# Cluster-sorted selective state-space scan with a normalised top-two mixture of experts

A Trainium2 kernel in raw Bass, and a series of changes to it. Each change is traced through the code, then its result is given.

Each engine runs its own instruction stream inside one block, and explicit semaphores order everything between them. After normalisation and routing, the scan runs as 64 units, eight chunks of 512 tokens times eight groups of 32 channels: ScalarE writes exponentials into a ring of four slots, VectorE scans them, GpSimd multiplies most of the results by the output coefficients, and the PE folds and transposes the sums. The same loops carry 71 expert tiles of 128 slots, whose token rows GpSimd gathers through `tab` and which the PE multiplies by weights held in SBUF. GpSimd adds expert tiles and scan results into `out` with indirect accumulating DMAs, all counted by the semaphore `added`. Counts such as `sum_done`, `y1_done`, `ya_done`, `gate_done` and `ye_done` guard the reuse of ring slots, PSUM banks and staging buffers.

## The inputs

The reference program's inputs, by name, type and shape:

~~~text
L0_attn_x: float32 [2, 2048, 256]
L0_attn_means: float32 [8, 256]
L0_attn_prompt_weight: float32 [16, 256]
L0_attn_x_proj_weight: float32 [64, 256]
L0_attn_dt_projs_weight: float32 [256, 32]
L0_attn_dt_projs_bias: float32 [256]
L0_attn_A_logs: float32 [256, 16]
L0_attn_Ds: float32 [256]
L0_ffn_w_gate: float32 [256, 8]
L0_ffn_w1: float32 [8, 256, 512]
L0_ffn_w3: float32 [8, 256, 512]
L0_ffn_w2: float32 [8, 512, 256]
~~~

## The kernel

This version passes the check below. Parts that the changes do not touch are left out, as marked.

~~~python
from contextlib import ExitStack
import concourse.bass as bass
from concourse import mybir
F32 = mybir.dt.float32
U32 = mybir.dt.uint32
I32 = mybir.dt.int32
ALU = mybir.AluOpType
ACT = mybir.ActivationFunctionType
AX = mybir.AxisListType.X
P = 128
BATCH, LEN, D = 2, 2048, 256
TOK = BATCH * LEN
NT = TOK // P
KC = D // P
NB = 8
NS, DTR = 16, 32
NX = DTR + 2 * NS
E, H = 8, 512
HC = H // P
ROWW = D + 1
FT = (2 * TOK) // P + E - 1
FTP = FT + 1
CH = 512
NCH = TOK // CH
CPB = LEN // CH
TPC = CH // P
DG = 32
G = D // DG
NH = 4
RING = 4
UNITS = NCH * G
REST = UNITS + 2
SINGLE = 3
SHARED = (3, 4, 6, 7)
SCAN_UNITS = {3: (0, 1), 6: (2, 3)}
XR, XT, YE = 6, 4, 3
CONST_LOADS, CONST2_LOADS = 5, 8
GRP = 8
NGRP = 2 * NT // GRP
HOT = 3
EARLY = 2
EPS_LN, EPS_NORM = 1e-5, 1e-12
BIG = 3.0e38
def program(nc, x_in, means_in, prompt_in, xproj_in, dtw_in, dtb_in, alog_in, ds_in, gate_in, w1_in, w3_in, w2_in, out):
    with ExitStack() as ctx:
        def sb(name, shape, dt=F32):
            return ctx.enter_context(nc.sbuf_tensor(name, shape, dt))
        def sem(name):
            return ctx.enter_context(nc.semaphore(name))
        def dram(name, shape):
            return nc.dram_tensor(name, shape, F32, kind="Internal").ap()
# ... lines 52 to 59 left out
        w1 = sb("w1", [P, E * KC * H])
        w3 = sb("w3", [P, E * KC * H])
        oh_b = [w3[:, h * GRP * 2 * FTP:(h + 1) * GRP * 2 * FTP].rearrange("p (t a j) -> p t a j", t=GRP, a=2)
                for h in range(HOT)]
        oh_a = [w3[:, 3456 + h * GRP * P:3456 + (h + 1) * GRP * P].rearrange("p (t j) -> p t j", t=GRP) for h in range(HOT)]
        spare = w3[:, 6528:7040]
        iota128 = spare[:, 0:P]
        low = spare[:, 128:192]
        high = spare[:, 192:256]
        whole = spare[:, 256:320].bitcast(I32)
        posf2 = spare[:, 320:384]
        prf = spare[:, 384:448].rearrange("p (a t) -> p a t", a=2)
        idp1 = spare[:, 448:480]
# ... lines 73 to 82 left out
        fold = sb("fold", [P, DG])
        skip = sb("skip", [P, D])
        dcol = sb("dcol", [P, KC])
        y1 = sb("y1", [P, P])
        tab = sb("tab", [P, FTP, 2])
        etab = sb("etab", [1, FTP], I32)
        pool = sb("pool", [P, 5128])
        xr = [pool[:, at:at + D] for at in (0, 256, 3072, 3328, 4352, 4608)]
        xt = [pool[:, at:at + D] for at in (512, 768, 3584, 3840)]
        sg = pool[:, 1024:2048].rearrange("p (s c) -> p s c", s=2)
        ht = pool[:, 2048:2560]
        ye = [pool[:, at:at + D] for at in (2560, 2816, 4096)]
        flat = ring[:, :, :, :].rearrange("p a b c -> p (a b c)")
        def prep_buffers(v, el1, osort):
            return dict(xsr=v[:, 0:TPC * (D + 1)].rearrange("p (t c) -> p t c", c=D + 1),
                        xd=v[:, 2056:2056 + CH // 2], el=[v[:, 2568:3080], el1],
                        dd=[v[:, 3080 + 1024 * h:4104 + 1024 * h].rearrange("p (k c) -> p k c", k=2) for h in range(KC)],
                        osort=osort)
        osort = [sb("osort0", [NB, CH])[:, :], sb("osort1", [NB, CH])[:, :]]
# ... lines 102 to 116 left out
        def cut(n, parts=P):
            r = room[0] if room[0][1] + n <= room[0][2] else room[1]
            a = r[1]
            r[1] += n
            assert r[1] <= r[2]
            return r[0][0:parts, a:a + n]
# ... lines 123 to 157 left out
        off = cut(NB)
        tli = cut(NB)
        posf = cut(NT)
        jt = cut(FTP, 1)
        ge = cut(FTP * NB, 1).rearrange("p (j k) -> p j k", k=NB)
        etf = cut(FTP, 1)
        lo2 = cut(BATCH * NB, NB).rearrange("p (b k) -> p b k", b=BATCH)
        lo1 = cut(BATCH, NB)
        hi1 = cut(BATCH, NB)
        c512 = cut(NCH, NB)
        mnat = nat[0:NB, 0:D]
        mnrm = nat[0:NB, D:2 * D]
        mjunk = nat[0:NB, 2 * D:3 * D]
# ... lines 171 to 177 left out
        def ps(name, cols):
            return ctx.enter_context(nc.psum_tensor(name, [P, cols], F32))
# ... lines 180 to 198 left out
        S = {n: sem(n) for n in names}
# ... lines 200 to 202 left out
        block = ctx.enter_context(nc.Block())
        def apart(eng):
            eng.sem_inc(S["passed"], 1)
        def shared(u):
            return u % G in SHARED and u != UNITS - 1
        def shares_by(u):
            return sum(shared(v) for v in range(u + 1))
        def x_turned(j):
            return py if j == 0 else pt if j <= REST else pb
        def experts_by(u):
            return max(0, u)
        LAST_SCANS = UNITS
        def scans_by(u):
            c, g = u // G, u % G
            return 0 if c == 0 else (c - 1) * TPC + sum(len(SCAN_UNITS[k]) for k in SCAN_UNITS if k <= g)
        def unit_of_expert(j):
            return min(j + 1, UNITS - 1)
        def landed_expert(j):
            return 16 * (1 + j + 1 + scans_by(unit_of_expert(j)) + (TPC if j > LAST_SCANS else 0))
        def landed_scan(c, n):
            u = (c + 1) * G + next(k for k in SCAN_UNITS if n in SCAN_UNITS[k])
            return 16 * (1 + experts_by(u - 1) + c * TPC + n + 1)
        @block.sync
        def _(sp):
# ... lines 227 to 229 left out
            with sp.Fori(1, NCH // 2) as i:
                for h in range(2):
                    sp.wait_ge(x_sem[h], 16 * i)
                    apart(sp)
                    sp.dma_start(xin[:, bass.ds(8 * i + 4 * h, TPC), :],
                                 x_v[bass.ds(2 * i + h, 1), :, :, :].rearrange("o p j d -> (o p) j d")).then_inc(x_sem[h], 16)
            def load_up(e, w, src):
                sp.dma_start(w[:, e * KC * H:(e + 1) * KC * H].rearrange("p (k h) -> p k h", k=KC),
                             src[e].rearrange("(k p) h -> p k h", p=P)).then_inc(S["w1_in" if w is w1 else f"w_in{e}"], 16)
            acc_v = out[0:TOK, :].rearrange("(q j p) d -> q p j d", p=P, j=TPC)
            for q in range(NCH):
                sp.wait_ge(x_sem[q % 2], 16 * (q // 2 + 1))
                sp.dma_start(acc_v[q], xin[:, TPC * q:TPC * q + TPC, :]).then_inc(S["acc_put"], 16)
            for e in range(E):
                load_up(e, w1, w1_in)
# ... lines 245 to 251 left out
            def load_sorted(c):
                sp.wait_ge(S[f"xs_put{c // CPB}"], 16 * NT // BATCH)
                if c >= 2:
                    sp.wait_ge(S["pr_tr"], c - 1)
                    sp.wait_ge(S["pr_ids"], c - 1)
                sp.dma_start(prep[c % 2]["xsr"], xs_v[c]).then_inc(S[f"xs_in{c % 2}"], 16)
            def store_dd(c):
                for h in range(KC):
                    sp.wait_ge(S["pr_du"], KC * c + h + 1)
                    sp.dma_start(dd_d[D * c + P * h:D * c + P * h + P, :],
                                 prep[c % 2]["dd"][h].rearrange("p k c -> p (k c)")).then_inc(S[f"dd_put{c % 2}{h}"], 16)
            def store_bc(c):
                sp.wait_ge(S["pr_xd"], c + 1)
                for n in range(2):
                    sp.dma_start(bc_d[c][:, CH // 2 * n:CH // 2 * n + CH // 2],
                                 prep[c % 2]["xd"][NX * n + DTR:NX * n + NX, :]).then_inc(S[f"bc_put{c % 2}"], 16)
            def load_dd(u):
                if u >= 2:
                    sp.wait_ge(S["exp_done"], u - 1)
                    sp.wait_ge(S["du_put"], u - 1)
                for q in range(P // DG):
                    sp.dma_start(dd[DG * q:DG * q + DG, u % 2, :, :].rearrange("p k c -> p (k c)"),
                                 dd_d[u * DG:u * DG + DG, :]).then_inc(dd_in[u % 2], 16)
            def load_bc(c, q):
                for r in range(2):
                    n = r * NS + NH * q
                    src = bc_d[c:c + 1, n:n + NH, :].rearrange("o n c -> o (n c)").to_broadcast([DG, NH * CH])
                    sp.dma_start(bc[DG * q:DG * q + DG, c % 2, r, :, :], src).then_inc(S["bc_in"], 16)
            def load_down(e):
                sp.dma_start(w2[:, e * HC * D:(e + 1) * HC * D].rearrange("p (k d) -> p k d", k=HC),
                             w2_in[e].rearrange("(k p) d -> p k d", p=P)).then_inc(S[f"w_in{e}"], 16)
            def count_landed(e):
                sp.wait_ge(S[f"w_in{e}"], 32)
                sp.sem_inc(S["w_landed"], 1)
            load_sorted(0)
            sp.wait_ge(S["acc_put"], 16 * NCH)
            sp.wait_ge(S["ln_rows0"], NT // 2)
# ... lines 289 to 323 left out
            for u in range(UNITS):
# ... lines 325 to 338 left out
                if g == 4 and c + 1 < NCH:
                    if c:
                        sp.wait_ge(S["hc_done"], G * c)
                        sp.wait_ge(S["hd_done"], len(SHARED) * c)
                    sp.wait_ge(S["bc_in"], 128 * (c + 1))
                if g >= 4 and c + 1 < NCH:
                    load_bc(c + 1, g - 4)
        @block.gpsimd
        def _(po):
# ... lines 348 to 351 left out
            po.affine_select(out=ident[:, :], in_=ident[:, :], compare_op=ALU.not_equal, fill=1.0, base=0,
                             pattern=[[-1, P]], channel_multiplier=1).then_inc(S["pool_const"], 1)
            for q in range(P // DG):
                po.affine_select(out=fold[:, :], in_=fold[:, :], compare_op=ALU.not_equal, fill=1.0, base=-DG * q,
                                 pattern=[[-1, DG]], channel_multiplier=1).then_inc(S["pool_step"], 1)
                po.wait_ge(S["pool_step"], 4 + q)
            po.affine_select(out=tri, in_=tri, compare_op=ALU.is_gt, fill=0.0, base=0,
                             pattern=[[1, P]], channel_multiplier=-1).then_inc(S["pool_const"], 1)
            po.iota(row_u.bitcast(I32)[:, :, D:D + 1], [[P, NT], [0, 1]], base=0, channel_multiplier=1).then_inc(S["pool_const"], 1)
            po.iota(iota128, [[1, P]], base=0, channel_multiplier=0, allow_small_or_imprecise_dtypes=True).then_inc(S["pool_const"], 1)
            po.iota(idp1, [[P, NT]], base=1, channel_multiplier=1, allow_small_or_imprecise_dtypes=True).then_inc(S["pool_const"], 1)
            po.iota(padid, [[0, 1]], base=TOK + 1, channel_multiplier=1, allow_small_or_imprecise_dtypes=True).then_inc(S["pool_const"], 1)
            po.iota(km8, [[1, NB]], base=-NB, channel_multiplier=0, allow_small_or_imprecise_dtypes=True).then_inc(S["pool_const"], 1)
            po.iota(jt, [[1, FTP]], base=0, channel_multiplier=0, allow_small_or_imprecise_dtypes=True).then_inc(S["pool_const"], 1)
            po.iota(c512, [[CH, NCH]], base=0, channel_multiplier=0, allow_small_or_imprecise_dtypes=True).then_inc(S["pool_const"], 1)
            po.iota(iota512[:, :], [[1, CH]], base=0, channel_multiplier=0, allow_small_or_imprecise_dtypes=True).then_inc(S["pool_const"], 1)
            def scatter(dst, index, t, done):
                po.indirect_dma_start(dst[:, :], bass.IndirectOffsetOnAxis(ap=index[:, t:t + 1], axis=0),
                                      row[:, t, 0:dst.shape[1]], None).then_inc(done, 16)
            for i in range(NCH // 2):
                po.wait_ge(S["ln_stats"], i + 1)
# ... lines 373 to 376 left out
            po.wait_ge(S["pad_ready"], 1)
            po.dma_start(out[TOK:TOK + P, :], pad).then_inc(S["added"], 16)
            po.wait_ge(S["pos_ready"], 1)
            po.wait_ge(S["ln_rows0"], NT // 2)
            po.wait_ge(S["pool_const"], 3)
            for t in range(NT):
                scatter(xs_d, pos_a, t, S[f"xs_put{t // (NT // BATCH)}"])
            def gather(j):
                if j >= XR:
                    po.wait_ge(S["xtr_done"], j - XR + 1)
                po.indirect_dma_start(xr[j % XR], None, xn_d[:, :],
                                      bass.IndirectOffsetOnAxis(ap=tab.bitcast(U32)[:, j, 0:1], axis=0)).then_inc(xr_in[j % XR], 16)
            def add_expert(j):
                po.wait_ge(S["ye_done"], j + 2)
                po.wait_ge(S["added"], landed_expert(j) - 16)
                po.indirect_dma_start(out[:, :], bass.IndirectOffsetOnAxis(ap=tab.bitcast(U32)[:, j, 0:1], axis=0),
                                      ye[j % YE], None, compute_op=ALU.add).then_inc(S["added"], 16)
            def add_scan(c, n, after):
                po.wait_ge(S["ya_done"], G * (c + 1))
                po.wait_ge(S["added"], after)
                po.indirect_dma_start(out[:, :], bass.IndirectOffsetOnAxis(ap=ids[:, TPC * c + n:TPC * c + n + 1], axis=0),
                                      ya[c % 2][:, n, :], None, compute_op=ALU.add).then_inc(S["added"], 16)
            def multiply(u, states):
                r = ring[:, u % RING, states, :].rearrange("p n c -> p (n c)")
                return po.tensor_tensor(r, r, bc[:, u // G % 2, 1, states, :].rearrange("p n c -> p (n c)"), ALU.mult)
# ... lines 402 to 412 left out
            for u in range(UNITS):
# ... lines 414 to 424 left out
                    done = multiply(u, slice(split, NH - 1 if shared(u) else NH))
                elif split < NH // 2:
                    done = multiply(u, slice(split, NH // 2))
                done.then_inc(S["hc_done"], 1)
                if j >= 0:
                    add_expert(j)
            for j in range(UNITS - 1, FT):
                if j + XR < FT:
                    gather(j + XR)
                add_expert(j)
                if j == LAST_SCANS:
                    for n in range(TPC):
                        add_scan(NCH - 1, n, landed_expert(j))
            po.wait_ge(S["added"], landed_expert(FT - 1))
        @block.scalar
        def _(ac):
            for group, name in ((((mnat, means_in), (pnat, prompt_in), (xpnat, xproj_in),
                                  (dtnat, dtw_in.rearrange("(k p) r -> p k r", p=P)),
                                  (wg[:, :, NB:2 * NB], gate_in.rearrange("(k p) e -> p k e", p=P))), "const_in"),
# ... lines 444 to 449 left out
                for dst, src in group:
                    ac.dma_start(dst, src).then_inc(S[name], 16)
            ac.wait_ge(S["const_in"], 16 * CONST_LOADS)
            ac.wait_ge(S["norm_sq"], 1)
# ... lines 454 to 462 left out
            ac.wait_ge(S["dve_const"], 1)
            ac.copy(cpT[:, DTR + NS:NX], py[0:NB, 0:NS]).then_inc(S["cp_ready"], 1)
            def deviation(i):
                ac.wait_ge(S["ln_var"], i + 1)
                ac.activation(sd, rt, ACT.Sqrt).then_inc(S["ln_sd"], 1)
            deviation(0)
            for q in range(NCH):
# ... lines 470 to 472 left out
                for k, src in enumerate((fa[q % 2], fb[q % 2])):
                    ac.copy(xnT[:, q % 2, k, :], src[:, :]).then_inc(S["ln_ev"], 1)
                if q % 2 == 0 and q + 2 < NCH:
                    deviation(q // 2 + 1)
                ac.wait_ge(S["ln_mm"], q + 3)
                ac.copy(lgT, pt[:, 0:P]).then_inc(S["ln_lgt"], 1)
            ac.wait_ge(S["sqrt_v"], 1)
            ac.activation(rn, var, ACT.Sqrt, scale=float(D)).then_inc(S["sqrt_done"], 1)
            ac.preload_act_table_set("natural_log_exp_and_others")
            ac.wait_ge(S["gap_ready"], 1)
# ... lines 483 to 485 left out
            def take_u(c):
                ac.wait_ge(S["pr_tr"], c + 1)
                if c >= 3:
                    ac.wait_ge(S["pr_x"], c - 2)
                    ac.wait_ge(S["pr_du"], KC * (c - 2))
                for k in range(KC):
                    ac.copy(ut[c % 3][:, k, :], rows_ps[c % 2][k]).then_inc(S["pr_ut"], 1)
            def take_x(c):
                xd = prep[c % 2]["xd"]
                ac.wait_ge(S["pr_x"], c + 1)
                if c >= 2:
                    ac.wait_ge(S[f"bc_put{c % 2}"], 32 * (c // 2))
                    for h in range(KC):
                        ac.wait_ge(S[f"pr_dp{h}"], c - 1)
                ac.copy(xd, x_ps[c % 2]).then_inc(S["pr_xd"], 1)
            def softplus_abs(c):
                for h in range(KC):
                    ac.wait_ge(S[f"pr_dp{h}"], c + 1)
                    if c >= 2:
                        ac.wait_ge(S["pr_de"], KC * (c - 2) + h + 1)
                    ac.activation(prep[c % 2]["el"][h], delta_ps[h][:, :], ACT.Abs, bias=dtb[:, h:h + 1]).then_inc(S["pr_ab"], 1)
            def softplus_exp(c):
                for h in range(KC):
                    e = prep[c % 2]["el"][h]
                    ac.wait_ge(S["pr_ab"], KC * c + h + 1)
                    ac.activation(e, e, ACT.Exp, scale=-1.0).then_inc(S["pr_ex"], 1)
            def softplus_ln(c):
                for h in range(KC):
                    e = prep[c % 2]["el"][h]
                    ac.wait_ge(S["pr_ex"], KC * c + h + 1)
                    ac.activation(e, e, ACT.Ln, bias=1.0).then_inc(S["pr_ln"], 1)
            def exps(u):
                ac.wait_ge(dd_in[u % 2], 64 * (u // 2 + 1))
                if u == 0:
                    ac.wait_ge(S["pr_tr"], NCH)
                    ac.wait_ge(S["pr_ids"], NCH)
                    ac.wait_ge(S["pr_du"], KC * (NCH - 2))
                elif u == 1:
                    ac.wait_ge(S["pr_du"], KC * NCH)
                    ac.wait_ge(S["bc_put1"], 32 * NCH // 2)
                    ac.wait_ge(S["dd_put10"], 16 * NCH // 2)
                elif u == 2:
                    ac.wait_ge(S["dd_put11"], 16 * NCH // 2)
                if u >= RING:
                    ac.wait_ge(S["sum_done"], u - RING + 1)
                g = u % G
                for n in range(NH):
                    ins = ac.activation(ring[:, u % RING, n, :], dd[:, u % 2, 0, :], ACT.Exp,
                                        scale=aneg[:, NH * g + n:NH * g + n + 1])
                ins.then_inc(S["exp_done"], 1)
            def put_du(u):
                if u:
                    ac.wait_ge(S["dbu_done"], 2 * u)
                else:
                    ac.wait_ge(dd_in[0], 64)
                    ac.wait_ge(S["pr_re"], KC * NCH)
                ac.copy(pd[:, :], dd[:, u % 2, 1, :]).then_inc(S["du_put"], 1)
            def take_y(u):
                c, g = u // G, u % G
                ac.wait_ge(S["ytr_done"], u + 1)
                if u + 1 < UNITS:
                    ac.wait_ge(S["sum_done"], u + 2)
                if g == 0 and c >= 2:
                    ac.wait_ge(S["added"], landed_scan(c - 2, TPC - 1))
                ac.copy(ya[c % 2][:, :, DG * g:DG * g + DG], pz[:, 384:512].rearrange("p (j d) -> p j d", j=TPC)).then_inc(S["ya_done"], 1)
            def take_sum(u):
                ac.wait_ge(S["sum_done"], u + 1)
                if u:
                    ac.wait_ge(S["ytr_done"], u)
                ac.copy(y1[:, :], pz[:, 256:384]).then_inc(S["y1_done"], 1)
            def evac_xt(j):
                ac.wait_ge(S["xtr_done"], j + 1)
                if j == 2:
                    ac.wait_ge(S["dd_put00"], 16 * NCH // 2)
                ac.copy(xt[j % XT], x_turned(j)[:, 0:D]).then_inc(S["xt_done"], 1)
            def weigh(g):
                ac.wait_ge(S["oh_b_done"], g + 1)
                for t in range(GRP):
                    at = GRP * g + t
                    ins = ac.activation(oh_b[g % HOT][:, t, 1, :], oh_b[g % HOT][:, t, 1, :], ACT.Copy,
                                        scale=prf[:, at // NT, at % NT:at % NT + 1])
                ins.then_inc(S["oh_p_done"], 1)
# ... lines 568 to 585 left out
            def gate(j):
                ac.wait_ge(S["a_done"], j + 1)
                if j >= 2:
                    ac.wait_ge(S["htr_done"], j - 1)
                ac.activation(sg[:, j % 2, :], fa[j % 2][:, :], ACT.Silu).then_inc(S["gate_done"], 1)
            def evac_ht(j):
                ac.wait_ge(S["htr_done"], j + 1)
                if j == 0:
                    ac.wait_ge(S["bc_put0"], 32 * NCH // 2)
                ac.copy(ht, pt[:, :]).then_inc(S["ht_done"], 1)
            def evac_y(j):
                ac.wait_ge(S["w2_done"], j + 1)
                if j >= YE:
                    ac.wait_ge(S["added"], landed_expert(j - YE))
                elif j == 2:
                    ac.wait_ge(S["dd_put01"], 16 * NCH // 2)
                ac.activation(ye[j % YE], py[:, 0:D], ACT.Copy, scale=tab[:, j, 1:2]).then_inc(S["ye_done"], 1)
            ac.sem_inc(S["ye_done"], 1)
            put_du(0)
            exps(0)
            ac.preload_act_table_set("silu_and_others")
            gate(0)
            evac_xt(1)
            ac.preload_act_table_set("exp_and_others")
            exps(1)
            for j in range(1, FT):
# ... lines 612 to 621 left out
                evac_ht(j - 1)
                if first:
                    if j >= SINGLE:
                        gate(j + 1)
                    if u + 1 < UNITS:
                        ac.preload_act_table_set("exp_and_others")
                if 3 <= u < UNITS + 3:
                    take_y(u - 3)
                if 2 <= u < UNITS + 2:
                    take_sum(u - 2)
                ahead = j + 1 if j < SINGLE else j + 2
                if ahead < FT:
                    evac_xt(ahead)
                if u + 1 < UNITS:
                    exps(u + 1)
                evac_y(j - 1)
# ... lines 638 to 642 left out
        def _(ve):
            chained = [0]
            def link(ins, base=0):
                chained[0] += 1
                ins.then_inc(S["chain"], 1)
                ve.wait_ge(S["chain"], base + chained[0])
            ve.memset(wg[:, :, 2 * NB:DG], 0.0)
            ve.memset(pad, 0.0).then_inc(S["pad_ready"], 1)
# ... lines 651 to 654 left out
            ve.wait_ge(S["const_in"], 16 * CONST_LOADS)
            ve.tensor_tensor_reduce(mjunk, mnat, mnat, 1.0, 0.0, ALU.mult, ALU.add, msum).then_inc(S["norm_sq"], 1)
            ve.wait_ge(S["norm_sqrt"], 1)
            link(ve.tensor_scalar(mrec, mrec, EPS_NORM, None, ALU.max))
            link(ve.reciprocal(mrec, mrec))
            ve.tensor_scalar(mnrm, mnat, mrec, None, ALU.mult).then_inc(S["norm_ready"], 1)
            before_ln = chained[0]
            LN_LINKS = 7
            with ve.Fori(0, NCH // 2) as i:
# ... lines 664 to 675 left out
                ve.tensor_copy(mean[:, bass.ds(q8, 2 * TPC)], mv[:, :, 0])
                ve.tensor_scalar(rt, mv[:, :, 1], EPS_LN, None, ALU.add).then_inc(S["ln_var"], 1)
                ve.wait_ge(S["ln_var"], i + 1)
                ve.wait_ge(S["ln_sd"], i + 1)
# ... lines 680 to 693 left out
            ve.wait_ge(S["const2_in"], 16 * CONST2_LOADS)
            ve.wait_ge(S["pool_const"], 1)
            for k in range(KC):
                ve.tensor_scalar(skip[:, P * k:P * k + P], ident[:, :], dcol[:, k:k + 1], None, ALU.mult).then_inc(S["skip_ready"], 1)
            ve.wait_ge(S["ln_rows1"], NT // 2)
            def over_k(v):
                return v.rearrange("p (t o) -> p t o", o=1).to_broadcast([P, NT, NB])
            def over_t(v):
                return v.rearrange("p (o k) -> p o k", o=1).to_broadcast([P, NT, NB])
            def first_largest(src, top, onehot):
                link(ve.tensor_reduce(top, src, AX, ALU.max))
                link(ve.tensor_tensor(eq, src, over_k(top), ALU.is_equal))
                link(ve.tensor_tensor(eq, eq, over_t(km8), ALU.mult))
                link(ve.tensor_reduce(mn8, eq, AX, ALU.min))
                link(ve.tensor_tensor(onehot, over_t(km8), over_k(mn8), ALU.is_equal))
            ve.wait_ge(S["ln_back"], 1)
            ve.wait_ge(S["pool_const"], 10)
            link(ve.tensor_copy(lg, pb[:, :].rearrange("p (t c) -> p t c", c=DG)[:, :, 0:2 * NB]))
            ve.wait_ge(S["sqrt_done"], 1)
            link(ve.tensor_tensor(rn, rn, rstd, ALU.mult))
            link(ve.tensor_scalar(rn, rn, EPS_NORM, None, ALU.max))
            link(ve.reciprocal(rn, rn))
            link(ve.tensor_tensor(sc, lg[:, :, 0:NB], over_k(rn), ALU.mult))
# ... lines 717 to 722 left out
            def tiles_last(v, kind):
                return v[:, 0:half].rearrange("p (b k i) -> p b k i", **by_i) if kind == 0 else \
                    v[:, half:2 * half].rearrange("p (k i) -> p k i", k=NB)
            def running_sum(a):
                link(ve.tensor_tensor_scan(cs[:, a:a + half], ones[:, 0:half], cn[:, a:a + half], 0.0, ALU.mult, ALU.add))
                link(ve.tensor_tensor(ex[:, a:a + half], cs[:, a:a + half], cn[:, a:a + half], ALU.subtract))
# ... lines 729 to 776 left out
            def cluster_rows(c):
                if c >= 2:
                    ve.wait_ge(S["pr_x"], c - 1)
                if c:
                    ve.wait_ge(S["pr_os"], c)
                osort = prep[c % 2]["osort"]
                link(ve.tensor_scalar(over, iota512[:, :], hi_c[:, c:c + 1], None, ALU.is_ge))
                ve.scalar_tensor_tensor(osort, iota512[:, :], lo_c[:, c:c + 1], over, ALU.is_ge, ALU.subtract).then_inc(S["pr_os"], 1)
            ve.wait_ge(S["aneg_exp"], 1)
            ve.tensor_scalar(aneg[:, :], aneg[:, :], -1.0, None, ALU.mult).then_inc(S["aneg_exp"], 1)
            def one_hots(g):
                at = GRP * g % NT
                shape = [P, GRP, FTP]
                if g >= HOT:
                    ve.wait_ge(S["inv_step"], g - HOT + 1)
                ve.tensor_tensor(oh_b[g % HOT][:, :, 1, :], iota128[:, 0:FTP].rearrange("p (o j) -> p o j", o=1).to_broadcast(shape),
                                 high[:, GRP * g:GRP * g + GRP].rearrange("p (t o) -> p t o", o=1).to_broadcast(shape),
                                 ALU.is_equal).then_inc(S["oh_e_done"], 1)
                ve.wait_ge(S["oh_e_done"], g + 1)
                ve.tensor_tensor(oh_b[g % HOT][:, :, 0, :], oh_b[g % HOT][:, :, 1, :],
                                 idp1[:, at:at + GRP].rearrange("p (t o) -> p t o", o=1).to_broadcast(shape),
                                 ALU.mult).then_inc(S["oh_b_done"], 1)
                shape = [P, GRP, P]
                ve.tensor_tensor(oh_a[g % HOT], iota128.rearrange("p (o j) -> p o j", o=1).to_broadcast(shape),
                                 low[:, GRP * g:GRP * g + GRP].rearrange("p (t o) -> p t o", o=1).to_broadcast(shape),
                                 ALU.is_equal).then_inc(S["oh_a_done"], 1)
            def slot_table():
                ve.wait_ge(S["inv_step"], NGRP)
                link(ve.tensor_scalar(tab[:, :, 1], inv[:, 0, :], 0.0, padid, ALU.is_equal, ALU.mult))
                link(ve.scalar_tensor_tensor(tab.bitcast(U32)[:, :, 0], inv[:, 0, :], -1.0, tab[:, :, 1], ALU.add, ALU.add))
                ve.tensor_copy(tab[:, :, 1], inv[:, 1, :]).then_inc(S["tab_ready"], 1)
            def take_ids(c):
                ve.wait_ge(S[f"xs_in{c % 2}"], 16 * (c // 2 + 1))
                ve.tensor_copy(ids[:, TPC * c:TPC * c + TPC], prep[c % 2]["xsr"].bitcast(U32)[:, :, D]).then_inc(S["pr_ids"], 1)
            def prepare(c):
# ... lines 812 to 814 left out
                for h in range(KC):
# ... lines 816 to 818 left out
                    ve.tensor_scalar(buf["dd"][h][:, 0, :], delta_ps[h][:, :], dtb[:, h:h + 1], 0.0, ALU.add,
                                     ALU.max).then_inc(S["pr_re"], 1)
                if c == 0:
                    expert_table()
                if c + 2 < NCH:
                    cluster_rows(c + 2)
                for h in range(KC):
# ... lines 826 to 828 left out
                    ve.wait_ge(S["pr_re"], n + 1)
                    ve.tensor_tensor(delta, delta, buf["el"][h], ALU.add).then_inc(S["pr_de"], 1)
                    ve.wait_ge(S["pr_de"], n + 1)
                    ve.wait_ge(S["pr_ut"], KC * (c + 1))
                    ve.tensor_tensor(du, delta, ut[c % 3][:, h, :], ALU.mult).then_inc(S["pr_du"], 1)
            def half_unit(u, half2):
# ... lines 835 to 841 left out
                if u and half2 == 0 and shared(u - 1):
                    ve.wait_ge(S["hd_done"], shares_by(u - 1))
                    ve.wait_ge(S["low_kept"], shares_by(u - 1))
                ve.tensor_tensor(pb[:, :].rearrange("p (n c) -> p n c", n=2),
                                 pd[:, :].rearrange("p (o c) -> p o c", o=1).to_broadcast([P, 2, CH]),
                                 bc[:, c % 2, 0, 2 * half2:2 * half2 + 2, :], ALU.mult).then_inc(S["dbu_done"], 1)
                ve.wait_ge(S["dbu_done"], 2 * u + half2 + 1)
                if half2 == 0:
                    ve.wait_ge(S["exp_done"], u + 1)
                for m in range(2):
                    n = 2 * half2 + m
                    r, b = ring[:, u % RING, n, :], pb[:, CH * m:CH * m + CH]
                    ve.tensor_tensor_scan(b if n == NH - 1 and shared(u) else r, r, b, state[:, NH * g + n:NH * g + n + 1],
                                          ALU.mult, ALU.add).then_inc(S["scan_done"], 1)
            def keep_states(u):
                g = u % G
                ve.wait_ge(S["scan_done"], 4 * u + 4)
                if not shared(u):
                    ve.tensor_reduce(state[:, NH * g:NH * g + NH], ring[:, u % RING, :, CH - 1:CH], AX, ALU.max).then_inc(S["h_ready"], 1)
                    return
                top = pb[:, CH:2 * CH]
                ve.tensor_reduce(state[:, NH * g:NH * g + NH - 1], ring[:, u % RING, 0:NH - 1, CH - 1:CH], AX, ALU.max).then_inc(S["h_ready"], 1)
                ve.tensor_tensor(ring[:, u % RING, NH - 1, :], top, bc[:, u // G % 2, 1, NH - 1, :], ALU.mult).then_inc(S["hd_done"], 1)
                ve.tensor_copy(state[:, NH * g + NH - 1:NH * g + NH], top[:, CH - 1:CH]).then_inc(S["low_kept"], 1)
            def expert_table():
                last = NB - 1
                link(ve.tensor_tensor(ge[:, :, 0:last], jt.rearrange("p (j o) -> p j o", o=1).to_broadcast([1, FTP, last]),
                                      ct[0:1, 0:last].rearrange("p (o k) -> p o k", o=1).to_broadcast([1, FTP, last]), ALU.is_ge))
                link(ve.tensor_reduce(etf, ge[:, :, 0:last], AX, ALU.add))
                ve.tensor_copy(etab[:, :], etf).then_inc(S["etab_ready"], 1)
            for g in range(NGRP):
                one_hots(g)
                if g in (4, 6):
                    cluster_rows(g // 2 - 2)
                if g == NGRP - 2:
                    take_ids(0)
# ... lines 878 to 881 left out
            def silu(j):
                ve.wait_ge(S["gate_done"], j + 1)
                ve.wait_ge(S["b_done"], j + 1)
                t = sg[:, j % 2, :]
                ve.tensor_tensor(t, t, fb[0][:, :], ALU.mult).then_inc(S["silu_done"], 1)
# ... lines 887 to 899 left out
            last_u = UNITS - 1
            ve.wait_ge(S["h_ready"], UNITS)
            r = ring[:, last_u % RING, NH // 2:NH, :].rearrange("p n c -> p (n c)")
            ve.tensor_tensor(r, r, bc[:, last_u // G % 2, 1, NH // 2:NH, :].rearrange("p n c -> p (n c)"),
# ... lines 904 to 907 left out
        def _(pe):
            pe.wait_ge(S["const_in"], 16 * CONST_LOADS)
            pe.wait_ge(S["pool_const"], 1)
            pe.wait_ge(S["norm_ready"], 1)
            for k in range(KC):
# ... lines 913 to 935 left out
            def turn_logits(q):
                pe.wait_ge(S["ln_lgt"], q + 1)
                return pe.transpose(pb[:, P * q:P * q + P], lgT, ident[:, :])
# ... lines 939 to 950 left out
            turn_logits(NCH - 1).then_inc(S["ln_back"], 1)
            pe.wait_ge(S["pool_const"], 2)
            for kind in range(2):
                pe.wait_ge(S["masks_ready"], kind + 1)
                masks = mk[:, kind, :, :].rearrange("p t k -> p (t k)")
                pe.matmul(pb[:, 512 * kind:512 * kind + 256], tri, masks, start=True, stop=True)
                pe.matmul(pb[:, 512 * kind + 256:512 * kind + 512], ones[:, 0:P], masks, start=True,
                          stop=True).then_inc(S["ranks_ready"], 1)
            def turn_rows(c):
                pe.wait_ge(S[f"xs_in{c % 2}"], 16 * (c // 2 + 1))
# ... lines 961 to 984 left out
            def project_delta(c):
                pe.wait_ge(S["pr_xd"], c + 1)
                for turn, done in ((0, "pr_dh"), (1, "pr_dp")):
                    for h in range(KC):
# ... lines 989 to 994 left out
                        pe.matmul(delta_ps[h][:, CH // 2 * n:CH // 2 * n + CH // 2], dtwT[at:at + DTR, P * h:P * h + P],
                                  prep[c % 2]["xd"][at:at + DTR, :], start=True, stop=True,
                                  tile_position=(at, 0)).then_inc(S[f"{done}{h}"], 1)
            def fold_states(u):
                pe.wait_ge(S["hc_done"], u + 1)
                if u + 1 == UNITS:
                    pe.wait_ge(S["hc_last"], 1)
                if shared(u):
                    pe.wait_ge(S["hd_done"], shares_by(u))
                if u:
                    pe.wait_ge(S["y1_done"], u)
                for n in range(NH):
                    for q in range(TPC):
                        ins = pe.matmul(pz[DG * q:DG * q + DG, 256:384], fold[:, :], ring[:, u % RING, n, P * q:P * q + P],
                                        start=(n == 0), stop=(n == NH - 1), tile_position=(0, DG * q))
                ins.then_inc(S["sum_done"], 1)
            def turn_y(u):
                pe.wait_ge(S["y1_done"], u + 1)
                if u:
                    pe.wait_ge(S["ya_done"], u)
                pe.transpose(pz[:, 384:512], y1[:, :], ident[:, :]).then_inc(S["ytr_done"], 1)
            def invert(g):
                pe.wait_ge(S["oh_a_done"], g + 1)
                pe.wait_ge(S["oh_p_done"], g + 1)
                for t in range(GRP):
                    ins = pe.matmul(py[:, 0:2 * FTP], oh_a[g % HOT][:, t, :], oh_b[g % HOT][:, t, :, :].rearrange("p a j -> p (a j)"),
                                    start=(g == 0 and t == 0), stop=(g == NGRP - 1 and t == GRP - 1))
                ins.then_inc(S["inv_step"], 1)
# ... lines 1023 to 1033 left out
            def turn_x(j):
                pe.wait_ge(xr_in[j % XR], 16 * (j // XR + 1))
                if j > REST:
                    pe.wait_ge(S["scan_done"], NH * UNITS)
                    pe.wait_ge(S["xt_done"], j)
                for k in range(KC):
                    ins = pe.transpose(x_turned(j)[:, P * k:P * k + P], xr[j % XR][:, P * k:P * k + P],
                                       ident[:, :])
                ins.then_inc(S["xtr_done"], 1)
            def expert_of(j):
                return pe.value_load(etab[0:1, j:j + 1], min_val=0, max_val=E - 1)
            def expert_landed(j, e):
                if j <= G:
                    pe.wait_ge(S["w_landed"], e + 1)
                    apart(pe)
            def turn_h(j):
                pe.wait_ge(S["silu_done"], j + 1)
                ahead = j + 2 if j + 1 < SINGLE else j + 3
                pe.wait_ge(S["xt_done"], min(ahead, FT))
                for k in range(HC):
                    ins = pe.transpose(pt[:, P * k:P * k + P], sg[:, j % 2, P * k:P * k + P], ident[:, :])
                ins.then_inc(S["htr_done"], 1)
            def up(j, e, w, dst, done):
                for k in range(KC):
                    ins = pe.matmul(dst[:, :], xt[j % XT][:, P * k:P * k + P],
                                    w[:, bass.ds(e * (KC * H) + H * k, H)], start=(k == 0), stop=(k == KC - 1))
                ins.then_inc(done, 1)
            def up_gate(j, e):
                pe.wait_ge(S["xt_done"], j + 1)
                if j >= 2:
                    pe.wait_ge(S["gate_done"], j - 1)
                up(j, e, w1, fa[j % 2], S["a_done"])
            def up_value(j, e):
                expert_landed(j, e)
                if j:
                    pe.wait_ge(S["silu_done"], j)
                up(j, e, w3, fb[0], S["b_done"])
            def down(j, e):
                for k in range(KC):
                    pe.matmul(py[:, P * k:P * k + P], xt[j % XT][:, P * k:P * k + P], skip[:, P * k:P * k + P], start=(k == 0),
                              stop=False)
                pe.wait_ge(S["ht_done"], j + 1)
                for k in range(HC):
                    ins = pe.matmul(py[:, 0:D], ht[:, P * k:P * k + P],
                                    w2[:, bass.ds(e * (HC * D) + D * k, D)], start=False, stop=(k == HC - 1))
                ins.then_inc(S["w2_done"], 1)
            pe.wait_ge(S["w1_in"], 16 * E)
            pe.wait_ge(S["skip_ready"], KC)
            pe.wait_ge(S["tab_ready"], 1)
# ... lines 1083 to 1092 left out
            for j in range(1, FT):
                u = j
                e_next = expert_of(j + 1) if j + 1 < FT else None
                if j == G + 1:
                    pe.wait_ge(S["w_landed"], E)
                if j < SINGLE:
                    up_gate(j, e_up)
                    up_value(j, e_up)
                    turn_h(j - 1)
                elif j % 2:
                    up_gate(j, e_up)
                    turn_h(j - 1)
                    up_gate(j + 1, e_next)
                    up_value(j, e_up)
                else:
                    up_value(j, e_up)
                    turn_h(j - 1)
                pe.wait_ge(S["ye_done"], j)
                if 3 <= u < UNITS + 3:
                    turn_y(u - 3)
                if 2 <= u < UNITS + 2:
                    fold_states(u - 2)
                pe.wait_ge(S["ht_done"], j)
                ahead = j + 1 if j < SINGLE else j + 2
                if ahead < FT:
                    turn_x(ahead)
                if 3 <= u < UNITS + 3:
                    pe.wait_ge(S["ya_done"], u - 2)
                if 2 <= u < UNITS + 2:
                    pe.wait_ge(S["y1_done"], u - 1)
                down(j - 1, e_down)
                if j == SINGLE - 1:
                    pe.wait_ge(S["xt_done"], j + 2)
                    turn_x(j + 2)
                e_down, e_up = e_up, e_next
            turn_h(FT - 1)
            pe.wait_ge(S["ye_done"], FT)
            down(FT - 1, e_down)
_INS = ["L0_attn_x", "L0_attn_means", "L0_attn_prompt_weight", "L0_attn_x_proj_weight", "L0_attn_dt_projs_weight",
        "L0_attn_dt_projs_bias", "L0_attn_A_logs", "L0_attn_Ds", "L0_ffn_w_gate", "L0_ffn_w1", "L0_ffn_w3", "L0_ffn_w2"]
_OUTS = [((TOK + P, D), "float32")]
def kernel(**inputs):
# ... lines 1135 to 1140 left out
    for name in _INS:
        a = _np.ascontiguousarray(inputs[name])
        arrays[f"in_{name}_dram"] = a
        args.append(nc.dram_tensor(f"in_{name}_dram", a.shape, _mybir.dt.from_np(a.dtype), kind="ExternalInput").ap())
    for i, (shape, dtype) in enumerate(_OUTS):
        dt = _mybir.dt.from_np(_np.dtype(dtype))
        args.append(nc.dram_tensor(f"out_{i}_dram", shape, dt, kind="ExternalOutput").ap())
# ... lines 1148 to 1152 left out
~~~

## The check

Each version is built for the chip and then run in the instruction-level simulator with its race detector on. The run must end, and the outputs must be finite and agree with the reference within bounds. A version can fail by a data race (a PSUM bank conflict among them), a semaphore race, a deadlock, NaN or inf, wrong values, a read of memory that it has not written, or a refusal by the build. The simulator fills memory that was never written with NaN and refuses most reads of bytes that still belong to an earlier tile.

## Change 1, to the kernel above

~~~diff
--- before.py
+++ after.py
@@ -31,6 +31,7 @@
 UNITS = NCH * G
 REST = UNITS + 2
 SINGLE = 3
+LAG = 3
 SHARED = (3, 4, 6, 7)
 SCAN_UNITS = {3: (0, 1), 6: (2, 3)}
 XR, XT, YE = 6, 4, 3
@@ -625,10 +626,10 @@
                         gate(j + 1)
                     if u + 1 < UNITS:
                         ac.preload_act_table_set("exp_and_others")
-                if 3 <= u < UNITS + 3:
-                    take_y(u - 3)
-                if 2 <= u < UNITS + 2:
-                    take_sum(u - 2)
+                if LAG < u <= UNITS + LAG:
+                    take_y(u - LAG - 1)
+                if LAG <= u < UNITS + LAG:
+                    take_sum(u - LAG)
                 ahead = j + 1 if j < SINGLE else j + 2
                 if ahead < FT:
                     evac_xt(ahead)
@@ -1099,31 +1100,30 @@
                     up_gate(j, e_up)
                     up_value(j, e_up)
                     turn_h(j - 1)
-                elif j % 2:
-                    up_gate(j, e_up)
-                    turn_h(j - 1)
-                    up_gate(j + 1, e_next)
-                    up_value(j, e_up)
                 else:
                     up_value(j, e_up)
                     turn_h(j - 1)
+                    if j % 2:
+                        up_gate(j + 1, e_next)
                 pe.wait_ge(S["ye_done"], j)
-                if 3 <= u < UNITS + 3:
-                    turn_y(u - 3)
-                if 2 <= u < UNITS + 2:
-                    fold_states(u - 2)
+                if LAG < u <= UNITS + LAG:
+                    turn_y(u - LAG - 1)
+                if LAG <= u < UNITS + LAG:
+                    fold_states(u - LAG)
                 pe.wait_ge(S["ht_done"], j)
                 ahead = j + 1 if j < SINGLE else j + 2
                 if ahead < FT:
                     turn_x(ahead)
-                if 3 <= u < UNITS + 3:
-                    pe.wait_ge(S["ya_done"], u - 2)
-                if 2 <= u < UNITS + 2:
-                    pe.wait_ge(S["y1_done"], u - 1)
+                if LAG < u <= UNITS + LAG:
+                    pe.wait_ge(S["ya_done"], u - LAG)
+                if LAG <= u < UNITS + LAG:
+                    pe.wait_ge(S["y1_done"], u - LAG + 1)
                 down(j - 1, e_down)
                 if j == SINGLE - 1:
                     pe.wait_ge(S["xt_done"], j + 2)
                     turn_x(j + 2)
+                if j >= SINGLE - 1 and j % 2 == 0 and j + 1 < FT:
+                    up_gate(j + 1, e_next)
                 e_down, e_up = e_up, e_next
             turn_h(FT - 1)
             pe.wait_ge(S["ye_done"], FT)
~~~

The change runs take_sum, take_y, fold_states and turn_y one iteration later through LAG, and moves odd experts' up_gate to the end of the preceding even iteration. Two things are to be checked: whether the sum_done count that exps(u + 1) awaits before reusing its ring slot is reachable in that iteration, and whether gate has finished with fa[j % 2] before the moved up_gate overwrites it.

With `LAG` = 3 the PE issues `fold_states(u - LAG)` in iteration u, and its last matmul brings `sum_done` to u - 2. `exps(u + 1)` waits for (u + 1) - `RING` + 1 = u - 2, so this iteration's fold is the one that releases its slot. That fold waits for `hc_done` and, where the unit is shared, `hd_done` of unit u - 3 and for `y1_done` at u - 3, which `take_sum(u - 4)` raised one iteration earlier. None of these comes from `exps(u + 1)`, so the count arrives, first as 1 at u = 3.

Even iterations from 2 close with `up_gate(j + 1, e_next)`, and odd ones from 3 issue it after `turn_h(j - 1)`, so each expert is issued once, in order. The closing call writes `fa[(j + 1) % 2]`, last read by `gate(j - 1)`. Its own wait is `gate_done` at j, which that gate's completion supplies. `gate(j - 1)` needs `a_done` at j and `htr_done` at j - 2, both from earlier PE instructions. The bank is free before it is overwritten.

Verdict: it passes the check.

Result: the version passed the check.

## Change 2, on top of change 1

~~~diff
--- before.py
+++ after.py
@@ -87,12 +87,14 @@
         y1 = sb("y1", [P, P])
         tab = sb("tab", [P, FTP, 2])
         etab = sb("etab", [1, FTP], I32)
+        need = sb("need", [1, FT - UNITS - 2], I32)
         pool = sb("pool", [P, 5128])
         xr = [pool[:, at:at + D] for at in (0, 256, 3072, 3328, 4352, 4608)]
         xt = [pool[:, at:at + D] for at in (512, 768, 3584, 3840)]
         sg = pool[:, 1024:2048].rearrange("p (s c) -> p s c", s=2)
         ht = pool[:, 2048:2560]
         ye = [pool[:, at:at + D] for at in (2560, 2816, 4096)]
+        ye_last = bc[:, 0, 1, :, :].rearrange("p n c -> p (n c)")
         flat = ring[:, :, :, :].rearrange("p a b c -> p (a b c)")
         def prep_buffers(v, el1, osort):
             return dict(xsr=v[:, 0:TPC * (D + 1)].rearrange("p (t c) -> p t c", c=D + 1),
@@ -162,6 +164,8 @@
         jt = cut(FTP, 1)
         ge = cut(FTP * NB, 1).rearrange("p (j k) -> p j k", k=NB)
         etf = cut(FTP, 1)
+        over_e = cut(FT - UNITS - 2, 1)
+        need_f = cut(FT - UNITS - 2, 1)
         lo2 = cut(BATCH * NB, NB).rearrange("p (b k) -> p b k", b=BATCH)
         lo1 = cut(BATCH, NB)
         hi1 = cut(BATCH, NB)
@@ -213,11 +217,14 @@
         def experts_by(u):
             return max(0, u)
         LAST_SCANS = UNITS
+        FREE = LAST_SCANS + 1
         def scans_by(u):
             c, g = u // G, u % G
             return 0 if c == 0 else (c - 1) * TPC + sum(len(SCAN_UNITS[k]) for k in SCAN_UNITS if k <= g)
         def unit_of_expert(j):
             return min(j + 1, UNITS - 1)
+        def weighed(j):
+            return ye[j % YE] if j < FREE else ye_last[:, D * (j - FREE):D * (j - FREE) + D]
         def landed_expert(j):
             return 16 * (1 + j + 1 + scans_by(unit_of_expert(j)) + (TPC if j > LAST_SCANS else 0))
         def landed_scan(c, n):
@@ -387,11 +394,15 @@
                     po.wait_ge(S["xtr_done"], j - XR + 1)
                 po.indirect_dma_start(xr[j % XR], None, xn_d[:, :],
                                       bass.IndirectOffsetOnAxis(ap=tab.bitcast(U32)[:, j, 0:1], axis=0)).then_inc(xr_in[j % XR], 16)
-            def add_expert(j):
+            def add_expert(j, others=None):
                 po.wait_ge(S["ye_done"], j + 2)
-                po.wait_ge(S["added"], landed_expert(j) - 16)
+                if others is None:
+                    po.wait_ge(S["added"], landed_expert(j) - 16)
+                else:
+                    po.wait_ge(S["added"], others)
+                    apart(po)
                 po.indirect_dma_start(out[:, :], bass.IndirectOffsetOnAxis(ap=tab.bitcast(U32)[:, j, 0:1], axis=0),
-                                      ye[j % YE], None, compute_op=ALU.add).then_inc(S["added"], 16)
+                                      weighed(j), None, compute_op=ALU.add).then_inc(S["added"], 16)
             def add_scan(c, n, after):
                 po.wait_ge(S["ya_done"], G * (c + 1))
                 po.wait_ge(S["added"], after)
@@ -429,13 +440,16 @@
                 done.then_inc(S["hc_done"], 1)
                 if j >= 0:
                     add_expert(j)
-            for j in range(UNITS - 1, FT):
+            for j in range(UNITS - 1, FREE):
                 if j + XR < FT:
                     gather(j + XR)
                 add_expert(j)
-                if j == LAST_SCANS:
-                    for n in range(TPC):
-                        add_scan(NCH - 1, n, landed_expert(j))
+            for n in range(TPC):
+                add_scan(NCH - 1, n, landed_expert(LAST_SCANS))
+            add_expert(FREE)
+            for j in range(FREE + 1, FT):
+                k = j - FREE - 1
+                add_expert(j, po.value_load(need[0:1, k:k + 1], min_val=landed_expert(FREE) - 16, max_val=landed_expert(FT - 1)))
             po.wait_ge(S["added"], landed_expert(FT - 1))
         @block.scalar
         def _(ac):
@@ -596,11 +610,14 @@
                 ac.copy(ht, pt[:, :]).then_inc(S["ht_done"], 1)
             def evac_y(j):
                 ac.wait_ge(S["w2_done"], j + 1)
-                if j >= YE:
+                if j >= FREE:
+                    ac.wait_ge(S["hc_done"], G * (NCH - 1))
+                    ac.wait_ge(S["hd_done"], len(SHARED) * (NCH - 1))
+                elif j >= YE:
                     ac.wait_ge(S["added"], landed_expert(j - YE))
                 elif j == 2:
                     ac.wait_ge(S["dd_put01"], 16 * NCH // 2)
-                ac.activation(ye[j % YE], py[:, 0:D], ACT.Copy, scale=tab[:, j, 1:2]).then_inc(S["ye_done"], 1)
+                ac.activation(weighed(j), py[:, 0:D], ACT.Copy, scale=tab[:, j, 1:2]).then_inc(S["ye_done"], 1)
             ac.sem_inc(S["ye_done"], 1)
             put_du(0)
             exps(0)
@@ -869,6 +886,12 @@
                 link(ve.tensor_tensor(ge[:, :, 0:last], jt.rearrange("p (j o) -> p j o", o=1).to_broadcast([1, FTP, last]),
                                       ct[0:1, 0:last].rearrange("p (o k) -> p o k", o=1).to_broadcast([1, FTP, last]), ALU.is_ge))
                 link(ve.tensor_reduce(etf, ge[:, :, 0:last], AX, ALU.add))
+                tail = slice(FREE + 1, FT)
+                link(ve.tensor_tensor(over_e, etf[:, tail], etf[:, FREE:FT - 1], ALU.not_equal))
+                link(ve.tensor_scalar(need_f, jt[:, tail], 16.0, float(landed_expert(FREE) - 16 - 16 * FREE), ALU.mult, ALU.add))
+                link(ve.tensor_tensor(over_e, over_e, need_f, ALU.mult))
+                link(ve.tensor_tensor_scan(need_f, ones[0:1, 0:FT - FREE - 1], over_e, float(landed_expert(FREE) - 16), ALU.mult, ALU.max))
+                ve.tensor_copy(need[:, :], need_f)
                 ve.tensor_copy(etab[:, :], etf).then_inc(S["etab_ready"], 1)
             for g in range(NGRP):
                 one_hots(g)
~~~

The change stages experts from FREE onward in ye_last and makes the later ones wait on added counts read from need, which expert_table computes. Two things are to be checked: whether all add_expert transfers allowed in flight together touch distinct rows of out, padding rows included, and whether every access to bc[:, 0, 1] has ended before evac_y writes ye_last there.

`FREE` is 65 and `landed_expert(FREE)` is 16 * (1 + 66 + 28 + 4) = 1584, so `need` starts from 1568 and rises only where `over_e` finds that `etf` changes. `etf` is 7 for every tile past the seventh bound, tiles without a token included. `slot_table` gives an empty slot on partition p the row TOK + 1 + p - 1 = TOK + p, in every tile.

The 71 tiles hold 9088 slots for 8192 rows. Where expert 7 has begun by tile 65 and its rows end before the last slot of tile 66, tiles 66 and 67 both have empty slots on the same partitions. `need` for 67 is then still 1568, although 66 raises `added` to 1600. Both transfers read and rewrite rows TOK + p unordered; the Trainium skill, "DMA: Bandwidth & Descriptors", says that even one ring does not protect an accumulate. Empty slots carry weight 0, so a chip would lose only zeros.

The other place holds: `evac_y` awaits `hc_done` 56 and `hd_done` 28, covering chunk 6, the last in `bc[:, 0]`.

Verdict: it fails with a data race.

Result: the version failed with a data race.

~~~text
RaceCondition: Single-core race (core 0)
READ(out_0_dram) without proper synchronization with prior op WRITE(out_0_dram) that updates added to 1600, but this READ only waited on added >= 1568. Both are SDMA packets (numbered per (queue, engine) ring, over the whole run, in the order their producers registered them): prior is packet #202 on SWDGE queue 0 (qPoolDynamic) engine 0; current is packet #203 on SWDGE queue 0 (qPoolDynamic) engine 0: same ring (engine 0), but no packet from #202 up to (not including) #203 carries DMB, and a bit on the later packet itself orders nothing before it. Remedy: DMB on the earlier packet (or one betw [cut]
[cut]
~~~

## Change 3, on top of change 1

~~~diff
--- before.py
+++ after.py
@@ -212,7 +212,7 @@
             return py if j == 0 else pt if j <= REST else pb
         def experts_by(u):
             return max(0, u)
-        LAST_SCANS = UNITS
+        LAST_SCANS = UNITS + 1
         def scans_by(u):
             c, g = u // G, u % G
             return 0 if c == 0 else (c - 1) * TPC + sum(len(SCAN_UNITS[k]) for k in SCAN_UNITS if k <= g)
~~~

The change raises LAST_SCANS by one, so the last chunk's add_scan calls follow add_expert(UNITS + 1) and landed_expert counts them one expert later. Two things are to be checked: whether landed_expert equals the true added total at every wait in add_expert, add_scan and evac_y, and whether take_y(UNITS - 1) is reachable without any added count that those scans must supply.

The pad store gives `added` its first 16, and each `add_expert(j)` waits for `landed_expert(j) - 16` before adding 16. `scans_by(63)` is 28, so with `LAST_SCANS` = 65, `landed_expert(65)` is 16 * (1 + 66 + 28) = 1520. The four last scans wait for 1520 and bring 64, making 1584. `add_expert(66)` waits for 1600 - 16 = 1584. `evac_y(68)` awaits 1520, which only expert 65's landing completes, and `evac_y(69)` awaits 1600. The formula and the issue order agree at every wait, through the final 1664.

`take_y(UNITS - 1)` runs in ScalarE iteration 67. Ahead of it, `take_y(56)` awaits 1248 and `evac_y(65)`, in iteration 66, awaits `landed_expert(62)` = 1472; neither includes a last scan. The last `gather`, for tile 70, is issued at j = 64, ahead of the scans, so the PE's `turn_x` is not starved. The first ScalarE wait that includes them is `evac_y(69)` in iteration 70. `ya_done` therefore reaches 64 and the scans proceed.

Verdict: it passes the check.

Result: the version passed the check.
